# A change to a kernel

A Trainium2 kernel in Tile for eight cores. Each change is traced through the code before it is run; then its result is given, and at the end why.

## The inputs

From the reference program:

~~~python
kernel_name = 'mk_flamingo_gated_d1_seqx_r8_20ba4e'
~~~

The reference program's inputs, by name, type and shape, before any split over the cores:

~~~text
x: bfloat16 [1, 1024, 128]
ctx_768: bfloat16 [1, 6404, 96]
g_xattn: bfloat16 [1]
g_ffn: bfloat16 [1]
L0_xattn_Wq: bfloat16 [128, 128]
L0_xattn_bq: bfloat16 [128]
L0_xattn_Wk: bfloat16 [96, 128]
L0_xattn_bk: bfloat16 [128]
L0_xattn_Wv: bfloat16 [96, 128]
L0_xattn_bv: bfloat16 [128]
L0_ffn_W1: bfloat16 [8, 128, 512]
L0_ffn_b1: bfloat16 [8, 512]
L0_ffn_W2: bfloat16 [8, 512, 128]
L0_ffn_b2: bfloat16 [8, 128]
L0_ffn_Wr: bfloat16 [128, 8]
L0_ffn_br: bfloat16 [8]
~~~

## The kernel

This version passes the check below.

~~~python
from concourse import bass, mybir
from concourse.masks import make_identity
F32 = mybir.dt.float32
BF16 = mybir.dt.bfloat16
I32 = mybir.dt.int32
L_MIN, L_MAX = 1e-15, 1e15
ACT = mybir.ActivationFunctionType
ALU = mybir.AluOpType
AX = mybir.AxisListType
ET = mybir.EngineType
def input_shard_spec():
    return {"x": (None, ("core_a", "core_b", "hbm"), None)}
def kernel(tc, ins, outs):
    nc = tc.nc
    x, ctx = ins["x"], ins["ctx_768"]
    out = outs[0]
    D, T, E, H = 128, 96, 8, 512
    sizes = [4, 8, 4, 8, 8, 8, 8, 3]
    first = [sum(sizes[:g]) for g in range(len(sizes))]
    SH, SH0 = 4, 16
    shared = (3, 4, 5, 6)
    groups = [list(range(4 * g, 4 * g + 4)) for g in range(4)]
    groups += [[SH0 + 4 * r + 2 * k + c for r in range(4 * h, 4 * h + 4) for c in range(2)] for h in range(2) for k in range(2)]
    groups += [[48, 49, 50]]
    G = len(groups)
    scale = 128.0 ** -0.5
    act, dve, pe, pool, sp = nc.scalar, nc.vector, nc.tensor, nc.gpsimd, nc.sync
    with tc.sbuf_pool(name="sb", bufs=1) as sb, tc.psum_pool(name="P", bufs=1) as P:
        halves = [sb.tile([128, 4, 128], BF16, name="every%d" % h) for h in range(2)]
        ctxT_sh = [sb.tile([T, 8, 2, 128], BF16, name="ctxT_sh%d" % k) for k in range(2)]
        cc_ctx = tc.collective(replica_groups=[list(range(8))], shared_outs=[t[:] for t in ctxT_sh + halves], sems=4)
        cc = cc_ctx.__enter__()
        cnt = [0]
        def bank(b, shape, dt, n="t"):
            cnt[0] += 1
            nm = "%s_%d" % (n, cnt[0])
            return P.tile(shape, dt, offset=2048 * b, name=nm, tag=nm)
        def S(shape, dt, n):
            return sb.tile(shape, dt, name=n, tag=n)
        with tc.manual_schedule(engines={ET.PE, ET.Activation, ET.DVE, ET.Pool, ET.SP}):
            x_bf = S([128, D], BF16, "x_bf")
            wq = S([128, 128], BF16, "wq")
            wk = S([96, 128], BF16, "wk")
            bq = S([128, 1], BF16, "bq")
            wv = S([98, 129], BF16, "wv")
            gg = S([128, 2], BF16, "gg")
            w1 = S([128, E, H], BF16, "w1")
            w2 = S([128, E, 4 * 128], BF16, "w2")
            warm = S([128, 512], BF16, "warm")
            dve.memset(warm[:], 0.0)
            dve.memset(wv[:, 128:129], 0.0)
            dve.memset(wv[96:98, 0:128], 0.0)
            dve.memset(wv[96:98, 128:129], 1.0)
            dve.memset(wv[96:97, 128:129], 0.0)
            c_view = ctx[0, 0:6400, :].rearrange("(p n) d -> p (n d)", p=128)
            c_nat = {}
            def c_nat_tile(g):
                n = min(50, first[g] + sizes[g]) - first[g]
                if g not in c_nat:
                    c_nat[g] = S([128, n * T], BF16, "c_nat%d" % g)
                return c_nat[g]
            def load_ctx(g):
                t = c_nat_tile(g)
                sp.dma_start(out=t[:], in_=c_view[:, first[g] * T:first[g] * T + t.shape[1]])
            act.preload_act_table_set("natural_log_exp_and_others")
            pid = act.partition_id()
            own = S([128, 2, 2 * T], BF16, "own")
            act.dma_start(out=own[:].rearrange("p k f -> p (k f)"), in_=c_view[:, bass.ds(pid * (SH * T) + SH0 * T, SH * T)])
            sp.dma_start(out=x_bf[:], in_=x[0])
            sp.dma_start(out=wq[:], in_=ins["L0_xattn_Wq"][:, :])
            sp.dma_start(out=wk[:], in_=ins["L0_xattn_Wk"][:, :])
            for g in (0, 1, 2, 7, 3):
                load_ctx(g)
            made = {}
            ones_b = S([128, 128], BF16, "ones_b")
            pool.memset(ones_b[:], 1.0)
            rtp = S([128, 128], BF16, "rtp")
            pool.memset(rtp[:], 0.0)
            b1T = S([128, 4, 2], F32, "b1T")
            yo = S([128, D], BF16, "yo")
            def S2(shape, dt, n):
                if n not in made:
                    made[n] = S(shape, dt, n)
                return made[n]
            pool.dma_start(out=bq[:], in_=ins["L0_xattn_bq"].rearrange("(p o) -> p o", o=1))
            id_b = S([128, 128], BF16, "id_b")
            make_identity(nc, id_b[:])
            c_aug = [S([128, n, T + 2], BF16, "c_aug%d" % g) for g, n in enumerate(sizes)]
            pool.memset(c_aug[7][:, 2, :], 0.0)
            pool.memset(c_aug[7][0:4, 2, T:T + 2], 1.0)
            pool.dma_start(out=c_aug[7][0:4, 2, 0:T], in_=ctx[0, 6400:6404, :])
            wr = S([128, 8], BF16, "wr")
            br = S([128, 8], BF16, "br")
            b1 = S([128, H], BF16, "b1")
            dve.memset(b1[:], 0.0)
            b2 = S([128, 128], BF16, "b2")
            dve.memset(b2[:], 0.0)
            pool.dma_start(out=wr[:], in_=ins["L0_ffn_Wr"][:, :])
            pool.dma_start(out=b1[0:8, :], in_=ins["L0_ffn_b1"][:, :])
            eps = S([128, 1], F32, "eps")
            dve.memset(eps[:], 1e-5)
            thv = S([98, 1], F32, "thv")
            dve.memset(thv[:], 1.0)
            for g in range(8):
                n = min(sizes[g], 50 - first[g])
                dve.memset(c_aug[g][:, 0:n, T:T + 2], 1.0)
            def warmup(b, k, n=512):
                t = bank(b, [128, 512], F32, "warm")
                for _ in range(k):
                    pe.matmul(t[:, 0:n], warm[:, 0:128], warm[:, 0:n], start=True, stop=True)
            def mean_of(src, tag, p):
                st = S([p, 6], F32, "st" + tag)
                dve.bn_stats(st[:], src)
                mv = S([p, 2], F32, "mv" + tag)
                dve.bn_aggr(mv[:], st[:])
                return mv
            flat = [t[:].rearrange("p r c k -> p (r c k)") for t in ctxT_sh]
            ctxT = [flat[g % 2][:, (g - 4) // 2 * 1024:(g - 4) // 2 * 1024 + 1024] if 4 <= g < 8 else S([96, len(groups[g]) * 128], BF16, "ctxT%d" % g)[:] for g in range(G)]
            send = [S([T, 2, 128], BF16, "send%d" % k) for k in range(2)]
            def home(n):
                k = max(k for k in range(8) if first[k] <= n)
                return k, n - first[k]
            def transp(g, b, copy, part=slice(0, 4)):
                p = bank(b, [96, 4, 128], BF16, "pt")
                ns = groups[g][part]
                for i, n in enumerate(ns):
                    k, j = home(n)
                    src = c_aug[7][:, 2, 0:T] if n == 50 else c_nat[k][:, j * T:(j + 1) * T]
                    pe.transpose(p[:, i, :], src, id_b[:])
                i = 128 * (part.start or 0)
                copy(ctxT[g][:, i:i + 128 * len(ns)], p[:, 0:len(ns), :].rearrange("p n k -> p (n k)"))
            def values(g, i):
                k, j = home(groups[g][i])
                return c_aug[k][:, j, :]
            mv1 = mean_of(x_bf[:], "1", 128)
            rs1 = S([128, 1], F32, "rs1")
            act.activation(rs1[:], mv1[:, 1:2], ACT.Ln, bias=eps[:])
            act.activation(rs1[:], rs1[:], ACT.Exp, scale=-0.5)
            warmup(2, 5)
            pw = bank(4, [128, 128], BF16)
            pe.transpose(pw[:], wq[:], id_b[:])
            wqT = S([128, 128], BF16, "wqT")
            dve.tensor_copy(wqT[:], pw[:])
            pw2 = bank(5, [128, 96], BF16)
            pe.transpose(pw2[:], wk[:], id_b[0:96, 0:96])
            wkT = S([128, 96], BF16, "wkT")
            dve.tensor_copy(wkT[:], pw2[:])
            warmup(7, 3, 128)
            xn = S([128, D], BF16, "xn")
            dve.tensor_scalar(xn[:], x_bf[:], mv1[:, 0:1], rs1[:], op0=ALU.subtract, op1=ALU.mult)
            pa = bank(4, [128, 96], F32)
            pe.matmul(pa[:], wqT[:], wkT[:], start=True, stop=True)
            am = S([128, 96], BF16, "am")
            act.activation(am[:], pa[:], ACT.Copy, scale=scale)
            def send_own(k):
                p = bank(3 - k, [T, 2, 128], BF16, "psend")
                for n in range(2):
                    pe.transpose(p[:, n, :], own[:, k, n * T:(n + 1) * T], id_b[:])
                dve.tensor_copy(send[k][:], p[:])
                inc = cc.remote_dma_broadcast_einops(ctxT_sh[k][:], send[k][:], remote_sem=cc.sems[2 + k], repeat="R p c f -> S p R c f")
                cc.wait_inc(cc.sems[2 + k], inc, acquire=[ctxT_sh[k][:]])
            def aug(g, eng=dve):
                n = min(sizes[g], 50 - first[g])
                eng.tensor_copy(c_aug[g][:, 0:n, 0:T], c_nat[g][:].rearrange("p (n d) -> p n d", d=T))
            send_own(0)
            px = bank(6, [128, 128], BF16)
            pe.transpose(px[:], xn[:], id_b[:])
            xnT = S([128, 128], BF16, "xnT")
            act.copy(xnT[:].rearrange("d (b a) -> d b a", b=8), px[:].rearrange("d (a b) -> d b a", b=8))
            send_own(1)
            pc = bank(5, [96, 1], F32)
            pe.matmul(pc[:], wkT[:], bq[:], start=True, stop=True)
            cb = S([96, 1], F32, "cb")
            act.activation(cb[:], pc[:], ACT.Copy, scale=scale)
            transp(0, 0, act.copy, slice(0, 2))
            pq = bank(6, [96, 128], F32)
            pe.matmul(pq[:], am[:], xnT[:], start=True, stop=True)
            qp = S([96, 128], BF16, "qp")
            dve.tensor_scalar(qp[:], pq[:], cb[:], None, op0=ALU.add)
            for g in shared[1:]:
                pool.memset(c_nat_tile(g)[0:1, 0:1], 0.0)
                load_ctx(g)
            sp.dma_start(out=wv[0:96, 0:128], in_=ins["L0_xattn_Wv"][:, :])
            sp.dma_start(out=wv[96:97, 0:128], in_=ins["L0_xattn_bv"].rearrange("(o d) -> o d", o=1))
            x_p = S([128, D], BF16, "x_p")
            sp.dma_start(out=x_p[:], in_=x[0].rearrange("(a b) d -> b a d", b=8))
            for h in range(2):
                e = slice(4 * h, 4 * h + 4)
                sp.dma_start(out=w1[:, e, :], in_=ins["L0_ffn_W1"][e].rearrange("e d h -> d e h"))
            for h in range(2):
                e = slice(4 * h, 4 * h + 4)
                sp.dma_start(out=w2[:, e, :], in_=ins["L0_ffn_W2"][e].rearrange("e (p c) d -> p e (c d)", c=4))
            aug(0, pool)
            aug(1, pool)
            pool.dma_start(out=gg[:, 0:1], in_=ins["g_xattn"].rearrange("(o d) -> o d", o=1).to_broadcast((128, 1)))
            pool.dma_start(out=gg[:, 1:2], in_=ins["g_ffn"].rearrange("(o d) -> o d", o=1).to_broadcast((128, 1)))
            pool.dma_start(out=br[:], in_=ins["L0_ffn_br"].rearrange("(o d) -> o d", o=1).to_broadcast((128, 8)))
            pool.dma_start(out=b2[0:8, :], in_=ins["L0_ffn_b2"][:, :])
            aug(3, pool)
            aug(7, pool)
            transp(0, 1, act.copy, slice(2, 4))
            transp(1, 7, dve.tensor_copy)
            o = bank(6, [98, 128], F32, "o")
            pts = [S([128, len(c), 128], BF16, "pts%d" % g) for g, c in enumerate(groups)]
            def pv(g):
                for n in range(len(groups[g])):
                    pe.matmul(o[:], values(g, n), pts[g][:, n, :], start=(g == 0 and n == 0), stop=(g == G - 1 and n == len(groups[g]) - 1))
            th = S([128, 2], F32, "th")
            sbank = [2, 3, 4, 5, 2, 4, 0, 2, 4]
            def scores(g):
                m = len(groups[g])
                ps = bank(sbank[g], [128, 8 if m > 4 else 4, 128], F32, "ps")
                for n in range(m):
                    pe.matmul(ps[:, n, :], ctxT[g][:, n * 128:(n + 1) * 128], qp[:], start=True, stop=True)
                act.activation(pts[g][:], ps[:, 0:m, :], ACT.Exp)
            for g in range(G - 1):
                scores(g)
                if g < 3:
                    transp((2, 3, 8)[g], (0, 1, 7)[g], dve.tensor_copy)
                if 3 <= g < 7:
                    aug((2, 4, 5, 6)[g - 3])
                if g == G - 2:
                    scores(G - 1)
                if g > 1:
                    pv(g - 2)
                if g == 6:
                    wv_c = S([98, 130], BF16, "wv_c")
                    mv_w = mean_of(wv[:, 0:128], "w", 98)
                    dve.tensor_scalar(wv_c[:, 0:128], wv[:, 0:128], mv_w[:, 0:1], None, op0=ALU.subtract)
                    dve.tensor_copy(wv_c[:, 128:129], wv[:, 128:129])
                    dve.tensor_copy(wv_c[:, 129:130], mv_w[:, 0:1])
                    mv_x = mean_of(x_p[:], "x", 128)
                    x_c = S([128, D], F32, "x_c")
                    dve.tensor_scalar(x_c[:], x_p[:], mv_x[:, 0:1], None, op0=ALU.subtract)
                    act.activation(th[:], gg[:], ACT.Exp, scale=2.0)
                    dve.tensor_scalar(th[:], th[:], 1.0, None, op0=ALU.add)
                    dve.reciprocal(th[:], th[:])
                    dve.tensor_scalar(th[:], th[:], -2.0, 1.0, op0=ALU.mult, op1=ALU.add)
                    dve.tensor_copy(thv[0:97], th[0:97, 0:1])
                    wr_f = S([128, 8], F32, "wr_f")
                    dve.tensor_copy(wr_f[:], wr[:])
                    br_f = S([128, 8], F32, "br_f")
                    dve.tensor_copy(br_f[:], br[:])
                    id_f = S([128, 128], F32, "id_f")
                    dve.tensor_copy(id_f[:], id_b[:])
            pv(G - 3)
            pv(G - 2)
            pv(G - 1)
            def finish(o, check):
                yb = [None] * 8
                hb = [None] * 8
                hbank = [2, 3, 4, 5, 0, 1, 2, 4]
                ybank = [6, 7]
                order = [0, 1, 2, 3, 6, 7, 4, 5]
                def prefill_h(e):
                    hb[e] = bank(hbank[e], [128, 4, 128], F32, "h")
                    for c in range(4):
                        pe.matmul(hb[e][:, c, :], b1[:, c::4], id_b[:, e:e + 1].to_broadcast((128, 128)), start=(c == 0), stop=False)
                def prefill_h5(k, b):
                    h5[k] = bank(b, [128, 2, 128], F32, "h")
                    for c in range(2):
                        pe.matmul(h5[k][:, c, :], b1[:, 2 * k + c::4], id_b[:, 5:6].to_broadcast((128, 128)), start=(c == 0), stop=False)
                oT = S2([98, 128], BF16, "oT")
                dve.tensor_scalar(oT[:], o[:], thv[:], None, op0=ALU.mult)
                flag = None
                if check:
                    lc = S([98, 128], F32, "lc")
                    nbad = S([98, 1], F32, "nbad")
                    dve.tensor_scalar(lc[96:98, :], o[96:98, :], L_MIN, L_MAX, op0=ALU.max, op1=ALU.min)
                prefill_h(4)
                h5 = [None, None]
                prefill_h5(0, 1)
                pat = bank(7, [128, 130], F32)
                pe.matmul(pat[:], oT[:], wv_c[:], start=True, stop=True)
                x2c = S2([128, D], F32, "x2c")
                dve.scalar_tensor_tensor(x2c[:], x_c[:], pat[:, 128:129], pat[:, 0:128], op0=ALU.mult, op1=ALU.add)
                eps_l = S2([128, 1], F32, "eps_l")
                dve.tensor_scalar(eps_l[:], pat[:, 128:129], pat[:, 128:129], 1e-5, op0=ALU.mult, op1=ALU.mult)
                rc = S2([128, 1], F32, "rc")
                dve.reciprocal(rc[:], pat[:, 128:129])
                m2 = S2([128, 1], F32, "m2")
                dve.scalar_tensor_tensor(m2[:], pat[:, 129:130], rc[:], mv_x[:, 0:1], op0=ALU.mult, op1=ALU.add)
                sq = S2([128, D], F32, "sq")
                ss = S2([128, 1], F32, "ss")
                act.activation(sq[:], x2c[:], ACT.Square, accum_out=ss[:])
                rs2 = S2([128, 1], F32, "rs2")
                act.activation(rs2[:], ss[:], ACT.Ln, scale=1.0 / 128, bias=eps_l[:])
                prefill_h(0)
                prefill_h(1)
                if check:
                    pb = bank(4, [128, 4, 128], BF16)
                    for c in range(4):
                        pe.transpose(pb[:, c, :], b1[:, c::4], id_b[:])
                px2 = bank(5, [128, 128], F32)
                pe.transpose(px2[:], x2c[:], id_f[:])
                x2T = S2([128, 128], F32, "x2T")
                act.activation(rs2[:], rs2[:], ACT.Exp, scale=-0.5)
                act.copy(x2T[:], px2[:])
                if check:
                    dve.scalar_tensor_tensor(lc[96:98, :], lc[96:98, :], 1.0, o[96:98, :], op0=ALU.mult, op1=ALU.not_equal, accum_out=nbad[96:98, :])
                    dve.tensor_copy(b1T[:], pb[:, :, 6:8])
                xn2 = S2([128, D], BF16, "xn2")
                dve.tensor_scalar(xn2[:], x2c[:], rs2[:], None, op0=ALU.mult)
                x2 = S2([128, D], F32, "x2")
                dve.tensor_scalar(x2[:], x2c[:], rc[:], m2[:], op0=ALU.mult, op1=ALU.add)
                prefill_h(2)
                px3 = bank(6, [128, 128], BF16)
                pe.transpose(px3[:], xn2[:], id_b[:])
                plg = bank(7, [128, 8], F32)
                pe.matmul(plg[:], x2T[:], wr_f[:], start=True, stop=True)
                prefill_h(3)
                if check:
                    _, flag = nc.values_load_multi_w_load_instructions(nbad[96:97, 0:1].bitcast(I32), engines=(ET.PE, ET.Activation, ET.DVE), skip_runtime_bounds_check_because="any nonzero bit pattern takes the branch")
                    flag = flag[0]
                xT = S2([128, 128], BF16, "xT")
                dve.tensor_copy(xT[:], px3[:])
                lgs = S2([128, 8], F32, "lgs")
                dve.scalar_tensor_tensor(lgs[:], plg[:], rs2[:], br_f[:], op0=ALU.mult, op1=ALU.add)
                top = S2([128, 8], F32, "top")
                dve.max(top[:], lgs[:])
                lgm = S2([128, 8], F32, "lgm")
                dve.tensor_scalar(lgm[:], lgs[:], top[:, 0:1], None, op0=ALU.subtract)
                hs = [S2([128, 4, 128], BF16, "hs%d" % e) for e in range(E)]
                def l1(e):
                    if e == 7:
                        prefill_h(e)
                    if e == 6:
                        hb[e] = bank(hbank[e], [128, 4, 128], F32, "h")
                    for c in range(4):
                        pe.matmul(hb[e][:, c, :], w1[:, e, c::4], xT[:], start=(e == 6), stop=(c == 3 or e == 6))
                def relu(e, eng, c=slice(0, 4)):
                    if eng is act:
                        act.activation(hs[e][:, c, :], hb[e][:, c, :], ACT.Relu)
                    else:
                        dve.tensor_scalar(hs[e][:, c, :], hb[e][:, c, :], 0.0, None, op0=ALU.max)
                def relu_b(e, eng, cs):
                    for c in cs:
                        b = b1T[:, c, e - 6:e - 5]
                        if eng is act:
                            act.activation(hs[e][:, c, :], hb[e][:, c, :], ACT.Relu, bias=b)
                        else:
                            dve.tensor_scalar(hs[e][:, c, :], hb[e][:, c, :], b, 0.0, op0=ALU.add, op1=ALU.max)
                rt = S2([128, 8], F32, "rt")
                sm = S2([128, 1], F32, "sm")
                ya = S2([128, D], F32, "ya")
                def l2(e):
                    yb[e] = bank({5: 3, 4: 2}.get(e, ybank[order.index(e) % 2]), [128, 128], F32, "y")
                    for c in range(4):
                        pe.matmul(yb[e][:], hs[e][:, c, :], w2[:, e, c * 128:(c + 1) * 128], start=(c == 0), stop=(c == 3))
                def comb(e, dst, add):
                    dve.scalar_tensor_tensor(dst[:], yb[e][:], rt[:, e:e + 1], add[:], op0=ALU.mult, op1=ALU.add)
                l1(0)
                relu(0, act)
                act.activation(lgm[:], lgm[:], ACT.Exp)
                l1(1)
                relu(1, act)
                l1(2)
                relu(2, dve)
                dve.scalar_tensor_tensor(rt[:], lgs[:], top[:, 1:2], lgm[:], op0=ALU.is_ge, op1=ALU.mult, accum_out=sm[:])
                dve.reciprocal(sm[:], sm[:])
                dve.tensor_scalar(rt[:], rt[:], sm[:], th[:, 1:2], op0=ALU.mult, op1=ALU.mult)
                (pool if check else dve).tensor_copy(rtp[:, 0:8], rt[:])
                l1(3)
                relu(3, act)
                l2(0)
                comb(0, ya, x2)
                l1(6)
                relu_b(6, act, range(4))
                l2(1)
                comb(1, ya, ya)
                l1(7)
                relu(7, act)
                prt = bank(3, [128, 128], BF16)
                pe.transpose(prt[:], rtp[:], id_b[:])
                rtT = S2([128, 128], BF16, "rtT")
                dve.tensor_copy(rtT[:], prt[:])
                l2(2)
                comb(2, ya, ya)
                l1(4)
                relu(4, act)
                pb2 = bank(3, [128, 128], F32)
                pe.matmul(pb2[:], rtT[:], b2[:], start=True, stop=True)
                dve.tensor_add(ya[:], ya[:], pb2[:])
                l2(3)
                comb(3, ya, ya)
                prefill_h5(1, 5)
                for k in range(2):
                    for c in range(2):
                        pe.matmul(h5[k][:, c, :], w1[:, 5, 2 * k + c::4], xT[:], start=False, stop=(c == 1))
                act.activation(hs[5][:, 0:2, :], h5[0][:], ACT.Relu)
                act.activation(hs[5][:, 2:4, :], h5[1][:], ACT.Relu)
                l2(6)
                comb(6, ya, ya)
                l2(7)
                comb(7, ya, ya)
                l2(4)
                comb(4, ya, ya)
                l2(5)
                comb(5, yo, ya)
                return flag
            flag = finish(o, True)
            with tc.If(flag != 0):
                mx = S([128, G], F32, "mx")
                for g in range(G):
                    nk = len(groups[g]) * 128 if g < G - 1 else 260
                    p = bank(2 * (g % 2), [128, 1024], F32, "S")
                    for c in range(0, nk, 512):
                        d = min(c + 512, nk)
                        pe.matmul(p[:, c:d], qp[:], ctxT[g][:, c:d], start=True, stop=True)
                    dve.reduce_max(mx[:, g:g + 1], p[:, 0:nk], axis=AX.X)
                negm = S([128, 1], F32, "negm")
                dve.tensor_reduce(negm[:], mx[:], axis=AX.X, op=ALU.max, negate=True)
                dm = S([128, 128], BF16, "dm")
                dve.tensor_scalar(dm[:], id_b[:], negm[:], None, op0=ALU.mult)
                o2 = bank(6, [98, 128], F32, "o")
                for g in range(G):
                    p = bank(2 * (g % 2), [128, 8, 128], F32, "ps")
                    for n in range(len(groups[g])):
                        pe.matmul(p[:, n, :], ones_b[:], dm[:], start=True, stop=False)
                        pe.matmul(p[:, n, :], ctxT[g][:, n * 128:(n + 1) * 128], qp[:], start=False, stop=True)
                    act.activation(pts[g][:], p[:, 0:len(groups[g]), :], ACT.Exp)
                    for n in range(len(groups[g])):
                        pe.matmul(o2[:], values(g, n), pts[g][:, n, :], start=(g == 0 and n == 0), stop=(g == G - 1 and n == len(groups[g]) - 1))
                finish(o2, False)
        incs = [
            cc.remote_dma_broadcast_einops(halves[h][:], yo[64 * h:64 * h + 64, :], remote_sem=cc.sems[h], repeat="R (b a) f -> S (R a) b f", sizes={"a": 16})
            for h in range(2)
        ]
        for h in range(2):
            cc.wait_inc(cc.sems[h], incs[h], acquire=[halves[h][:]])
        cc_ctx.__exit__(None, None, None)
        rows = out[0].rearrange("(p b) d -> p b d", b=8)
        for h in range(2):
            sp.dma_start(out=rows[:, 4 * h:4 * h + 4, :], in_=halves[h][:])
~~~

## The check

Each version is built for the chip and then run in the instruction-level simulator with its race detector on. The run must end, and the outputs must be finite and agree with the reference within bounds. A version can fail by a data race, a semaphore race, a deadlock, NaN or inf, wrong values, a read of memory that it has not written, or a refusal by the build. The simulator fills memory that was never written with NaN and refuses most reads of bytes that still belong to an earlier tile. Tile gives a tile its slot at its first write; tiles of one tag take their slots in the order in which the code first writes them, while other ready work may be reordered; a deadlock over slots is found when the kernel is built. The race detector takes semaphore waits and drains, with what follows from them, as order. Queue order serves between TensorE's matmuls and transposes, except in the row-tile case below; on another engine it does not order a compute instruction's write after an earlier compute instruction's read, whatever the distance. It also counts as data races, when nothing orders them, two engines on one PSUM bank and 32-partition quadrant, reads included; two matmuls from different row tiles of one tiling mode into one bank and quadrant; and two Pool instructions in which different Q7 cores both read or both write the same 16 partitions, the cores being counted from each operand's start partition. A wait on an engine's compute instruction covers its earlier compute instructions. Most reads of SBUF or PSUM bytes last written under another tensor's name are refused, padding included.

## Change 1, to the kernel above

~~~diff
--- before.py
+++ after.py
@@ -295,31 +295,29 @@
                 pe.transpose(px2[:], x2c[:], id_f[:])
                 x2T = S2([128, 128], F32, "x2T")
                 act.activation(rs2[:], rs2[:], ACT.Exp, scale=-0.5)
-                act.copy(x2T[:], px2[:])
                 if check:
-                    dve.scalar_tensor_tensor(lc[96:98, :], lc[96:98, :], 1.0, o[96:98, :], op0=ALU.mult, op1=ALU.not_equal, accum_out=nbad[96:98, :])
                     dve.tensor_copy(b1T[:], pb[:, :, 6:8])
+                dve.tensor_copy(x2T[:], px2[:])
                 xn2 = S2([128, D], BF16, "xn2")
                 dve.tensor_scalar(xn2[:], x2c[:], rs2[:], None, op0=ALU.mult)
-                x2 = S2([128, D], F32, "x2")
-                dve.tensor_scalar(x2[:], x2c[:], rc[:], m2[:], op0=ALU.mult, op1=ALU.add)
                 prefill_h(2)
+                plg = bank(7, [128, 8], F32)
+                pe.matmul(plg[:], x2T[:], wr_f[:], start=True, stop=True)
                 px3 = bank(6, [128, 128], BF16)
                 pe.transpose(px3[:], xn2[:], id_b[:])
-                plg = bank(7, [128, 8], F32)
-                pe.matmul(plg[:], x2T[:], wr_f[:], start=True, stop=True)
                 prefill_h(3)
-                if check:
-                    _, flag = nc.values_load_multi_w_load_instructions(nbad[96:97, 0:1].bitcast(I32), engines=(ET.PE, ET.Activation, ET.DVE), skip_runtime_bounds_check_because="any nonzero bit pattern takes the branch")
-                    flag = flag[0]
+                lgs = S2([128, 8], F32, "lgs")
+                dve.scalar_tensor_tensor(lgs[:], plg[:], rs2[:], br_f[:], op0=ALU.mult, op1=ALU.add)
                 xT = S2([128, 128], BF16, "xT")
                 dve.tensor_copy(xT[:], px3[:])
-                lgs = S2([128, 8], F32, "lgs")
-                dve.scalar_tensor_tensor(lgs[:], plg[:], rs2[:], br_f[:], op0=ALU.mult, op1=ALU.add)
                 top = S2([128, 8], F32, "top")
                 dve.max(top[:], lgs[:])
                 lgm = S2([128, 8], F32, "lgm")
                 dve.tensor_scalar(lgm[:], lgs[:], top[:, 0:1], None, op0=ALU.subtract)
+                x2 = S2([128, D], F32, "x2")
+                dve.tensor_scalar(x2[:], x2c[:], rc[:], m2[:], op0=ALU.mult, op1=ALU.add)
+                if check:
+                    dve.scalar_tensor_tensor(lc[96:98, :], lc[96:98, :], 1.0, o[96:98, :], op0=ALU.mult, op1=ALU.not_equal, accum_out=nbad[96:98, :])
                 hs = [S2([128, 4, 128], BF16, "hs%d" % e) for e in range(E)]
                 def l1(e):
                     if e == 7:
@@ -343,44 +341,45 @@
                 rt = S2([128, 8], F32, "rt")
                 sm = S2([128, 1], F32, "sm")
                 ya = S2([128, D], F32, "ya")
+                yb_acc = S2([128, D], F32, "yb")
                 def l2(e):
                     yb[e] = bank({5: 3, 4: 2}.get(e, ybank[order.index(e) % 2]), [128, 128], F32, "y")
                     for c in range(4):
                         pe.matmul(yb[e][:], hs[e][:, c, :], w2[:, e, c * 128:(c + 1) * 128], start=(c == 0), stop=(c == 3))
                 def comb(e, dst, add):
                     dve.scalar_tensor_tensor(dst[:], yb[e][:], rt[:, e:e + 1], add[:], op0=ALU.mult, op1=ALU.add)
+                act.activation(lgm[:], lgm[:], ACT.Exp)
                 l1(0)
                 relu(0, act)
-                act.activation(lgm[:], lgm[:], ACT.Exp)
-                l1(1)
-                relu(1, act)
-                l1(2)
-                relu(2, dve)
                 dve.scalar_tensor_tensor(rt[:], lgs[:], top[:, 1:2], lgm[:], op0=ALU.is_ge, op1=ALU.mult, accum_out=sm[:])
                 dve.reciprocal(sm[:], sm[:])
                 dve.tensor_scalar(rt[:], rt[:], sm[:], th[:, 1:2], op0=ALU.mult, op1=ALU.mult)
                 (pool if check else dve).tensor_copy(rtp[:, 0:8], rt[:])
+                l1(1)
+                relu(1, act)
+                l1(2)
+                relu(2, act)
                 l1(3)
-                relu(3, act)
                 l2(0)
                 comb(0, ya, x2)
+                relu(3, dve)
                 l1(6)
                 relu_b(6, act, range(4))
                 l2(1)
-                comb(1, ya, ya)
-                l1(7)
-                relu(7, act)
+                dve.tensor_scalar(yb_acc[:], yb[1][:], rt[:, 1:2], None, op0=ALU.mult)
                 prt = bank(3, [128, 128], BF16)
                 pe.transpose(prt[:], rtp[:], id_b[:])
                 rtT = S2([128, 128], BF16, "rtT")
                 dve.tensor_copy(rtT[:], prt[:])
+                l1(7)
+                relu(7, act)
                 l2(2)
                 comb(2, ya, ya)
+                pb2 = bank(3, [128, 128], F32)
+                pe.matmul(pb2[:], rtT[:], b2[:], start=True, stop=True)
+                dve.tensor_add(yb_acc[:], yb_acc[:], pb2[:])
                 l1(4)
                 relu(4, act)
-                pb2 = bank(3, [128, 128], F32)
-                pe.matmul(pb2[:], rtT[:], b2[:], start=True, stop=True)
-                dve.tensor_add(ya[:], ya[:], pb2[:])
                 l2(3)
                 comb(3, ya, ya)
                 prefill_h5(1, 5)
@@ -390,13 +389,17 @@
                 act.activation(hs[5][:, 0:2, :], h5[0][:], ACT.Relu)
                 act.activation(hs[5][:, 2:4, :], h5[1][:], ACT.Relu)
                 l2(6)
-                comb(6, ya, ya)
+                comb(6, yb_acc, yb_acc)
                 l2(7)
                 comb(7, ya, ya)
                 l2(4)
-                comb(4, ya, ya)
+                comb(4, yb_acc, yb_acc)
                 l2(5)
-                comb(5, yo, ya)
+                comb(5, ya, ya)
+                dve.tensor_add(yo[:], ya[:], yb_acc[:])
+                if check:
+                    _, flag = nc.values_load_multi_w_load_instructions(nbad[96:97, 0:1].bitcast(I32), engines=(ET.PE, ET.Activation, ET.DVE), skip_runtime_bounds_check_because="any nonzero bit pattern takes the branch")
+                    flag = flag[0]
                 return flag
             flag = finish(o, True)
             with tc.If(flag != 0):
~~~

### Trace

1. The hunks in diff order.
 - a) `act.copy(x2T[:], px2[:])` becomes a DVE copy after `b1T` (bank 5 read).
 - b) The `lc ... not_equal ... o[96:98, :]` instruction leaves its place before `xn2` and goes after `lgm` (reads bank 6, writes `nbad`).
 - c) `x2` moves after `lgm` (SBUF only).
 - d) `plg` (bank 7) goes before `px3` (bank 6), and `lgs` before `xT`.
 - e) The `flag` load moves to the end of `finish`.
 - f) A new accumulator `yb_acc`, [128, 128] F32, 512 bytes per partition.
 - g) The `lgm` Exp, the `rt` group, relu(2), relu(3), `prt`, l1(7) and `pb2` are reordered (banks 2, 3, 4, 5).
 - h) The combs are split over `ya` and `yb_acc`, and a final `tensor_add` into `yo` is added.

2. Hunk a. `pe.transpose(px2[:], x2c[:], id_f[:])` writes bank 5, and DVE may read PSUM and write SBUF. The next tile in bank 5 is `hb[3]`, from `prefill_h(3)`, written after the copy in code order. In bank 4, `pb` is read by the `b1T` copy and `prefill_h(2)` writes bank 4 after it. Both hand-overs run forward. PE waits for `x2T` at `plg`, which is after the copy. This closes.

3. Hunk d, bank 7. `pat` occupies bank 7. Its reads are `x2c`, `eps_l`, `rc` and `m2`, all before `plg` in the code, and the moved `x2` takes only `x2c`, `rc` and `m2` from SBUF. `plg` is read by `lgs`, which now stands directly after `prefill_h(3)`. The next tile in bank 7 is y of expert 1, much later. This closes.

4. Hunks b and d, bank 6. `o = bank(6, [98, 128], F32, "o")` takes 512 bytes per partition at offset 12288. Its accessors in the first `finish` are:
 - `dve.tensor_scalar(oT[:], o[:], thv[:], ...)`, before everything else.
 - `dve.tensor_scalar(lc[96:98, :], o[96:98, :], L_MIN, L_MAX, ...)`, early.
 - `dve.scalar_tensor_tensor(lc[96:98, :], lc[96:98, :], 1.0, o[96:98, :], ...)`, the moved one.
 Now `px3 = bank(6, [128, 128], BF16)` takes 256 bytes at the same offset 12288, on all 128 partitions. Its first write is `pe.transpose(px3[:], xn2[:], id_b[:])`. Partitions 96 and 97, columns 0 to 63 of `o`, are the same bytes. Question: does `o` end before `px3` begins?

5. Before the change the `not_equal` instruction stood ahead of `xn2`, so DVE had finished with `o` before `xn2` existed, and the transpose of `xn2` came after that. After the change the DVE order is: `b1T`, `x2T`, `xn2`, `lgs`, `xT` (reads `px3`), `top`, `lgm`, `x2`, then `not_equal` (reads `o`). So the last read of `o` stands after both the write and the read of `px3`, in the code and on the DVE queue.

6. The wait that follows. A tile's slot is given up after all its accessors, and `px3` needs the bytes at its first write.
 - PE: `transpose(px3)` waits for the release of `o`, thus for `not_equal`.
 - DVE: `not_equal` is behind `dve.tensor_copy(xT[:], px3[:])` on the DVE queue, which the Trainium skill on PSUM calls strict FIFO.
 - `xT` waits for `transpose(px3)`.
 This is a cycle: PE on DVE, DVE on PE. The block sits under `tc.manual_schedule` with DVE and PE among its engines, so the written order is what would be issued and `not_equal` is not pulled forward. There is no second buffer, since pool `P` has `bufs=1` and each bank tile has an explicit offset and its own tag.

7. Could the builder instead place `px3` over `o` without asking for its release, because the offset is explicit? Then the transpose would overwrite partitions 96 and 97, and the later read of `o[96:98, :]` would meet bytes last written under the name of `px3`, which the check refuses. The printed lines do not show how pinned offsets are released, but neither case lets the version run. The rule that a slot is taken at first write and released after every access points to the cycle.

8. Hunk g, remaining banks.
 - Bank 2: `hb[0]`, read by relu(0), then `hb[6]`, then y of expert 4 after relu_b(6). Forward.
 - Bank 3: `hb[1]` (relu(1)), `prt` (read by `rtT`), `pb2` (read by `tensor_add`), y of expert 5. Forward.
 - Bank 4: `hb[2]`, read by relu(2, act), then `hb[7]` with l1(7) after it. Forward.
 - Bank 5: `px2`, `hb[3]` read by relu(3, dve), then `prefill_h5(1, 5)`. Forward.
 - Banks 6 and 7: y0, y2 and y6, and y1, y3 and y7, each read by its combination before the next is written. Forward.

9. Hunk h. `yb_acc` is first written by `yb[1]` times `rt[:, 1:2]`, then `pb2`, experts 6 and 4 are added. `ya` takes `x2` and experts 0, 2, 3, 7 and 5. All eight experts, the bias term and the residual are counted once. `rt` is written before `comb(0)`. `tensor_add` takes two SBUF operands that start in the same quadrant, and `yo` is bf16 as before. The name "yb" is new among the SBUF names. The values hold.

10. Hunk e. `nbad[96:97]` is written by the `not_equal` instruction, which precedes the `flag` load in code order, and `flag` is returned before `tc.If`. The second `finish(o2, False)` skips that read, so `o2` in bank 6 ends at `oT` and the cycle does not recur there.

11. The weighing. Arithmetic, the other banks and the flag close. One fault stands on every schedule: `px3` takes bank 6 while `o` still has a DVE read queued behind a consumer of `px3`. The expected result is a deadlock over bank 6 found at the build. The lesser possibility is a refused read of `o` after `px3` has covered it.

Verdict before the run: it deadlocks (chance of passing: 3 in 100).

### Result

The version deadlocked.

~~~text
concourse.bass_interp.DeadlockException: Deadlock detected!
Tile t_36_520 (needed by I-521, InstMatmult from kernel.py::307) is waiting for a slot of tag 't_36' (without tag= or offset=, a tile's tag is its name) of pool 'P' (bufs=1); live tiles on the bytes of that tag's free slots: o_14_285.
If tiles on the same bytes must be live at the same time, give one of them other bytes, for example with offset= or a larger ring window.
Core 0, ins I-523, InstMatmult from kernel.py::258 deadlocked waiting for instruction I-521, InstMatmult from kernel.py::307 to start in instruction I-523
Core 0, ins I-524, InstMatmult from kernel.py::258 deadlocked waiting for instruction I-523, InstMatmult from kernel.py::258 to start in instruction I-524
Core 0, ins I-525, InstMatmult from kernel.py::258 deadlocked waiting for instruction I-523, InstMatmult from kernel.py::258 to start in instruction I-525
Core 0, ins I-530, InstTensorCopy from kernel.py::312 deadlocked waiting for instruction I-521, InstMatmult from kernel.py::307 to complete in instruction I-530
Core 0, ins I-532, InstMax from kernel.py::314 deadlocked waiting for instruction I-530, InstTensorCopy from kernel.py::312 to start in instruction I-532
Core 0, ins I-534, InstTensorScalarPtr from kernel.py::316 deadlocked waiting for instruction I-532, InstMax from kernels/t
~~~

## Trying a fix

Steps 4 to 6 found it: `t_36_520` is `px3`, needed by I-521 while `o_14_285` is live, and I-530 is the `xT` copy waiting for I-521. The `not_equal` read must precede `px3`; placing it directly after `xn2` leaves the other moves intact.

~~~diff
--- before.py
+++ after.py
@@ -301,4 +301,6 @@
                 xn2 = S2([128, D], BF16, "xn2")
                 dve.tensor_scalar(xn2[:], x2c[:], rs2[:], None, op0=ALU.mult)
+                if check:
+                    dve.scalar_tensor_tensor(lc[96:98, :], lc[96:98, :], 1.0, o[96:98, :], op0=ALU.mult, op1=ALU.not_equal, accum_out=nbad[96:98, :])
                 prefill_h(2)
                 plg = bank(7, [128, 8], F32)
@@ -317,6 +319,4 @@
                 x2 = S2([128, D], F32, "x2")
                 dve.tensor_scalar(x2[:], x2c[:], rc[:], m2[:], op0=ALU.mult, op1=ALU.add)
-                if check:
-                    dve.scalar_tensor_tensor(lc[96:98, :], lc[96:98, :], 1.0, o[96:98, :], op0=ALU.mult, op1=ALU.not_equal, accum_out=nbad[96:98, :])
                 hs = [S2([128, 4, 128], BF16, "hs%d" % e) for e in range(E)]
                 def l1(e):
~~~

The last read of `o` now stands before the first write of `px3`, and on DVE it waits for neither `plg` nor `px3`, so bank 6 is handed over forward. `lc` is written earlier and `nbad` still precedes the flag load. No tile is added. The remaining risk is a fault in the reordered expert section or the late flag load that the deadlock hid; the bank hand-overs recounted there all run forward. Chance of passing: 88 in 100.

The patched version passed the check.

The run confirms that ending `o` before `px3` begins removes the deadlock, and that the reordered expert section and the late flag load pass the check; the patched version was not run on a chip. The patch cures the fault for the check. It gives up part of hunk b: the `not_equal` read again stands before `lgs` and `xT`. Directly before `px3`'s transpose, after `plg`'s matmul, would be the same place on the DVE queue, since no DVE instruction stands between; that placing was not run.

## Why change 1 failed

The rule comes from the message: a tile waits for its slot while another tile is live on those bytes, and here that wait reached back through DVE's own queue. Before the change the `not_equal` read stood ahead of `xn2`, which the transpose into `px3` takes as its operand, so `o` had ended before the transpose could need its bytes.

On a chip. The build stops while the instructions are being ordered, so no program exists and nothing reaches a chip.

The trace in hindsight. The verdict before the run was right. Steps 4 to 6 decided it and hold.

Step 7 left open how pinned offsets are released, as a doubt about the builder. The message settles it: the new tile waits for the live tile, and no overwriting takes place. The failing version stopped before the arithmetic and bank hand-overs of steps 8 to 10 could run; the patched version ran the first `finish` with them and passed.

To carry over. When an access of a tile pinned by offset is moved later in a manually scheduled kernel, find the next tile pinned to the same bytes and check that the access still stands before every instruction on its own queue that waits, directly or through another queue, for the first write of that next tile.
